# Python-side helper classes of a raw Bass transformer layer kernel: the object that carries shared buffers and input access patterns, and the semaphore helpers

A Trainium2 kernel in raw Bass, reviewed for correctness before it was run.

## The reference

~~~python
import numpy as np
import jax
import jax.numpy as jnp
def _softmax(x, axis=-1):
    return jax.nn.softmax(x, axis=axis)
def _gelu(x):
    return jax.nn.gelu(x, approximate=True)
def _silu(x):
    return jax.nn.silu(x)
def _sigmoid(x):
    return jax.nn.sigmoid(x)
def _layernorm(x, axis=-1, eps=1e-05):
    m = jnp.mean(x, axis=axis, keepdims=True)
    v = jnp.var(x, axis=axis, keepdims=True)
    return (x - m) / jnp.sqrt(v + eps)
def _scatter_add(tgt, idx, src, axis=0):
    return tgt.at[idx].add(src)
def _segment_sum(src, seg, n):
    return jax.ops.segment_sum(src, seg, n)
kernel_name = 'mk_lm_tower_d1_tok_ids1024_r4_4f51e9'
def setup_inputs(seed: int=0):
    np.random.seed(seed)
    _w = jnp.asarray
    def _rec_inputs():
        import jax
        import jax.numpy as jnp
        _rk = jax.random.key(seed)
        x = jax.random.randint(jax.random.fold_in(_rk, 1), (8, 256), 0, 200, jnp.int32)
        return x
    x = _rec_inputs()
    def _L0_tok_setup():
        import jax, jax.numpy as jnp
        import numpy as np
        NUM_LEVELS = 32
        SCALE = 0.15
        OPEN_TOKENS = jnp.array([40, 91, 123], dtype=jnp.int32)
        CLOSE_TOKENS = jnp.array([41, 93, 125], dtype=jnp.int32)
        def _compute_levels(token_ids, num_levels):
            is_open = (token_ids[..., None] == OPEN_TOKENS).any(-1)
            is_close = (token_ids[..., None] == CLOSE_TOKENS).any(-1)
            delta = is_open.astype(jnp.int32) - is_close.astype(jnp.int32)
            def step(lvl, d):
                lvl = jnp.clip(lvl + d, 0, num_levels - 1)
                return (lvl, lvl)
            init = jnp.zeros(token_ids.shape[0], dtype=jnp.int32)
            _, levels = jax.lax.scan(step, init, delta.T)
            return levels.T
        key = jax.random.key(seed)
        k1, k2 = jax.random.split(key)
        token_ids = jax.random.randint(k1, (8, 2048), 0, 200, dtype=jnp.int32)
        level_emb = jax.random.normal(k2, (NUM_LEVELS, 256), dtype=jnp.float32)
        return {'token_ids': token_ids, 'level_emb': level_emb}
    _L0_tok_all = _L0_tok_setup()
    _L0_tok_in = {k: v for k, v in _L0_tok_all.items() if k in ('level_emb',)}
    del _L0_tok_all
    def _L0_attn_setup():
        import jax, jax.numpy as jnp
        import numpy as np
        import math
        D_MODEL = 256
        NUM_HEADS = 16
        D_K = D_MODEL // NUM_HEADS
        MAX_LEN = 512
        B, S = (2, 256)
        key = jax.random.key(seed)
        ks = jax.random.split(key, 10)
        lin_scale = 1.0 / math.sqrt(D_MODEL)
        Wq = jax.random.uniform(ks[0], (D_MODEL, D_MODEL), jnp.float32, -lin_scale, lin_scale)
        Wk = jax.random.uniform(ks[1], (D_MODEL, D_MODEL), jnp.float32, -lin_scale, lin_scale)
        Wv = jax.random.uniform(ks[2], (D_MODEL, D_MODEL), jnp.float32, -lin_scale, lin_scale)
        Wo = jax.random.uniform(ks[3], (D_MODEL, D_MODEL), jnp.float32, -lin_scale, lin_scale)
        bq = jnp.zeros((D_MODEL,), jnp.float32)
        bk = jnp.zeros((D_MODEL,), jnp.float32)
        bv = jnp.zeros((D_MODEL,), jnp.float32)
        bo = jnp.zeros((D_MODEL,), jnp.float32)
        er_bound = math.sqrt(6.0 / (MAX_LEN + D_K))
        Er = jax.random.uniform(ks[4], (MAX_LEN, D_K), jnp.float32, -er_bound, er_bound)
        x = jax.random.normal(ks[5], (B, S, D_MODEL), jnp.float32)
        return {'x': x, 'Wq': Wq, 'bq': bq, 'Wk': Wk, 'bk': bk, 'Wv': Wv, 'bv': bv, 'Wo': Wo, 'bo': bo, 'Er': Er}
    _L0_attn_all = _L0_attn_setup()
    _L0_attn_in = {k: v for k, v in _L0_attn_all.items() if k in ('Wq', 'bq', 'Wk', 'bk', 'Wv', 'bv', 'Wo', 'bo', 'Er')}
    del _L0_attn_all
    def _L0_ffn_setup():
        import jax, jax.numpy as jnp
        import numpy as np
        D_MODEL = 256
        N_HEADS = 16
        D_HEAD = D_MODEL // N_HEADS
        N_EXPERTS = 8
        TOP_K = 2
        D_FF = 512
        EPS = 1e-06
        def rmsnorm(x, w):
            return x * jax.lax.rsqrt(jnp.mean(x * x, axis=-1, keepdims=True) + EPS) * w
        def swiglu(x, w_gate, w_up, w_down):
            return jax.nn.silu(x @ w_gate) * (x @ w_up) @ w_down
        key = jax.random.key(seed)
        ks = jax.random.split(key, 16)
        s = 0.02
        B, S = (2, 512)
        return {'X': jax.random.normal(ks[0], (B, S, D_MODEL), dtype=jnp.float32), 'norm1_w': jnp.ones((D_MODEL,), jnp.float32), 'norm2_w': jnp.ones((D_MODEL,), jnp.float32), 'wq': jax.random.normal(ks[1], (D_MODEL, D_MODEL), jnp.float32) * s, 'wk': jax.random.normal(ks[2], (D_MODEL, D_MODEL), jnp.float32) * s, 'wv': jax.random.normal(ks[3], (D_MODEL, D_MODEL), jnp.float32) * s, 'wo': jax.random.normal(ks[4], (D_MODEL, D_MODEL), jnp.float32) * s, 'router_w': jax.random.normal(ks[5], (D_MODEL, N_EXPERTS), jnp.float32) * s, 'sh_gate': jax.random.normal(ks[6], (D_MODEL, D_FF), jnp.float32) * s, 'sh_up': jax.random.normal(ks[7], (D_MODEL, D_FF), jnp.float32) * s, 'sh_down': jax.random.normal(ks[8], (D_FF, D_MODEL), jnp.float32) * s, 'e_gate': jax.random.normal(ks[9], (N_EXPERTS, D_MODEL, D_FF), jnp.float32) * s, 'e_up': jax.random.normal(ks[10], (N_EXPERTS, D_MODEL, D_FF), jnp.float32) * s, 'e_down': jax.random.normal(ks[11], (N_EXPERTS, D_FF, D_MODEL), jnp.float32) * s}
    _L0_ffn_all = _L0_ffn_setup()
    _L0_ffn_in = {k: v for k, v in _L0_ffn_all.items() if k in ('norm1_w', 'norm2_w', 'wq', 'wk', 'wv', 'wo', 'router_w', 'sh_gate', 'sh_up', 'sh_down', 'e_gate', 'e_up', 'e_down')}
    del _L0_ffn_all
    return {'x': x, 'L0_tok_level_emb': _L0_tok_in['level_emb'], 'L0_attn_Wq': _L0_attn_in['Wq'], 'L0_attn_bq': _L0_attn_in['bq'], 'L0_attn_Wk': _L0_attn_in['Wk'], 'L0_attn_bk': _L0_attn_in['bk'], 'L0_attn_Wv': _L0_attn_in['Wv'], 'L0_attn_bv': _L0_attn_in['bv'], 'L0_attn_Wo': _L0_attn_in['Wo'], 'L0_attn_bo': _L0_attn_in['bo'], 'L0_attn_Er': _L0_attn_in['Er'], 'L0_ffn_norm1_w': _L0_ffn_in['norm1_w'], 'L0_ffn_norm2_w': _L0_ffn_in['norm2_w'], 'L0_ffn_wq': _L0_ffn_in['wq'], 'L0_ffn_wk': _L0_ffn_in['wk'], 'L0_ffn_wv': _L0_ffn_in['wv'], 'L0_ffn_wo': _L0_ffn_in['wo'], 'L0_ffn_router_w': _L0_ffn_in['router_w'], 'L0_ffn_sh_gate': _L0_ffn_in['sh_gate'], 'L0_ffn_sh_up': _L0_ffn_in['sh_up'], 'L0_ffn_sh_down': _L0_ffn_in['sh_down'], 'L0_ffn_e_gate': _L0_ffn_in['e_gate'], 'L0_ffn_e_up': _L0_ffn_in['e_up'], 'L0_ffn_e_down': _L0_ffn_in['e_down']}
def reference(x, L0_tok_level_emb, L0_attn_Wq, L0_attn_bq, L0_attn_Wk, L0_attn_bk, L0_attn_Wv, L0_attn_bv, L0_attn_Wo, L0_attn_bo, L0_attn_Er, L0_ffn_norm1_w, L0_ffn_norm2_w, L0_ffn_wq, L0_ffn_wk, L0_ffn_wv, L0_ffn_wo, L0_ffn_router_w, L0_ffn_sh_gate, L0_ffn_sh_up, L0_ffn_sh_down, L0_ffn_e_gate, L0_ffn_e_up, L0_ffn_e_down):
    import jax
    import jax.numpy as jnp
    def _L0_tok_ref(token_ids, level_emb):
        import jax, jax.numpy as jnp
        import numpy as np
        NUM_LEVELS = 32
        SCALE = 0.15
        OPEN_TOKENS = jnp.array([40, 91, 123], dtype=jnp.int32)
        CLOSE_TOKENS = jnp.array([41, 93, 125], dtype=jnp.int32)
        def _compute_levels(token_ids, num_levels):
            is_open = (token_ids[..., None] == OPEN_TOKENS).any(-1)
            is_close = (token_ids[..., None] == CLOSE_TOKENS).any(-1)
            delta = is_open.astype(jnp.int32) - is_close.astype(jnp.int32)
            def step(lvl, d):
                lvl = jnp.clip(lvl + d, 0, num_levels - 1)
                return (lvl, lvl)
            init = jnp.zeros(token_ids.shape[0], dtype=jnp.int32)
            _, levels = jax.lax.scan(step, init, delta.T)
            return levels.T
        levels = _compute_levels(token_ids, NUM_LEVELS)
        hierarchy_pos = level_emb[levels]
        return hierarchy_pos * SCALE
    def _L0_attn_ref(x, Wq, bq, Wk, bk, Wv, bv, Wo, bo, Er):
        import jax, jax.numpy as jnp
        import numpy as np
        import math
        D_MODEL = 256
        NUM_HEADS = 16
        D_K = D_MODEL // NUM_HEADS
        MAX_LEN = 512
        B, S = (2, 256)
        Bsz, Slen, Dm = x.shape
        H, dk = (NUM_HEADS, D_K)
        def proj(W, b):
            y = jnp.einsum('bsd,ed->bse', x, W) + b
            return y.reshape(Bsz, Slen, H, dk).transpose(0, 2, 1, 3)
        Q = proj(Wq, bq)
        K = proj(Wk, bk)
        V = proj(Wv, bv)
        AC = jnp.einsum('bhid,bhjd->bhij', Q, K)
        rel_pos = jnp.arange(Slen - 1, -Slen, -1)
        idx = rel_pos + (Slen - 1)
        Er_emb = Er[idx]
        BD_full = jnp.einsum('bhid,md->bhim', Q, Er_emb)
        i_idx = jnp.arange(Slen)[:, None]
        m_idx = Slen - 1 - i_idx + jnp.arange(Slen)[None, :]
        BD = BD_full[:, :, i_idx, m_idx]
        scores = (AC + BD) / math.sqrt(dk)
        attn = jax.nn.softmax(scores, axis=-1)
        out = jnp.einsum('bhij,bhjd->bhid', attn, V)
        out = out.transpose(0, 2, 1, 3).reshape(Bsz, Slen, Dm)
        return jnp.einsum('bsd,ed->bse', out, Wo) + bo
    def _L0_ffn_ref(X, norm1_w, norm2_w, wq, wk, wv, wo, router_w, sh_gate, sh_up, sh_down, e_gate, e_up, e_down):
        import jax, jax.numpy as jnp
        import numpy as np
        D_MODEL = 256
        N_HEADS = 16
        D_HEAD = D_MODEL // N_HEADS
        N_EXPERTS = 8
        TOP_K = 2
        D_FF = 512
        EPS = 1e-06
        def rmsnorm(x, w):
            return x * jax.lax.rsqrt(jnp.mean(x * x, axis=-1, keepdims=True) + EPS) * w
        def swiglu(x, w_gate, w_up, w_down):
            return jax.nn.silu(x @ w_gate) * (x @ w_up) @ w_down
        B, S, d = X.shape
        scale = 1.0 / jnp.sqrt(jnp.asarray(D_HEAD, X.dtype))
        h = rmsnorm(X, norm1_w)
        q = (h @ wq).reshape(B, S, N_HEADS, D_HEAD)
        k = (h @ wk).reshape(B, S, N_HEADS, D_HEAD)
        v = (h @ wv).reshape(B, S, N_HEADS, D_HEAD)
        scores = jnp.einsum('bshd,bthd->bhst', q, k) * scale
        attn = jax.nn.softmax(scores, axis=-1)
        ctx = jnp.einsum('bhst,bthd->bshd', attn, v).reshape(B, S, d)
        X = X + ctx @ wo
        h2 = rmsnorm(X, norm2_w).reshape(B * S, d)
        logits = h2 @ router_w
        probs = jax.nn.softmax(logits, axis=-1)
        topw, topi = jax.lax.top_k(probs, TOP_K)
        topw = jax.nn.softmax(topw, axis=-1)
        combine = jnp.sum(jax.nn.one_hot(topi, N_EXPERTS, dtype=h2.dtype) * topw[..., None], axis=1)
        shared = swiglu(h2, sh_gate, sh_up, sh_down)
        gate = jnp.einsum('td,edf->etf', h2, e_gate)
        up = jnp.einsum('td,edf->etf', h2, e_up)
        eout = jnp.einsum('etf,efd->etd', jax.nn.silu(gate) * up, e_down)
        spec = jnp.einsum('etd,te->td', eout, combine)
        moe_out = (shared + spec).reshape(B, S, d)
        return X + moe_out
    h = _L0_tok_ref(x, L0_tok_level_emb)
    h = h + _L0_attn_ref(_layernorm(h, axis=-1), L0_attn_Wq, L0_attn_bq, L0_attn_Wk, L0_attn_bk, L0_attn_Wv, L0_attn_bv, L0_attn_Wo, L0_attn_bo, L0_attn_Er)
    h = h + _L0_ffn_ref(_layernorm(h, axis=-1), L0_ffn_norm1_w, L0_ffn_norm2_w, L0_ffn_wq, L0_ffn_wk, L0_ffn_wv, L0_ffn_wo, L0_ffn_router_w, L0_ffn_sh_gate, L0_ffn_sh_up, L0_ffn_sh_down, L0_ffn_e_gate, L0_ffn_e_up, L0_ffn_e_down)
    return h
_drawn_inputs = setup_inputs
def setup_inputs(seed=0):
    import zlib
    import numpy as np
    out = dict(_drawn_inputs(seed))
    spreads = {'L0_attn_bq': (0.0, 0.329),
     'L0_attn_bk': (0.0, 2.0),
     'L0_attn_bv': (0.0, 0.1),
     'L0_attn_bo': (0.0, 0.1),
     'L0_ffn_norm1_w': (1.0, 0.6),
     'L0_ffn_norm2_w': (1.0, 0.6)}
    factors = {'L0_attn_Er': 8.0,
     'L0_ffn_wq': 8.0,
     'L0_ffn_wk': 8.0,
     'L0_ffn_router_w': 4.582,
     'L0_ffn_e_gate': 3.769,
     'L0_ffn_e_up': 3.645,
     'L0_ffn_e_down': 3.78,
     'L0_ffn_sh_gate': 2.856,
     'L0_ffn_sh_down': 2.745}
    for name, (base, spread) in spreads.items():
        noise = np.random.default_rng([zlib.crc32(name.encode()), seed]).standard_normal(out[name].shape)
        drawn = base * np.exp(spread * noise) if base else spread * noise
        out[name] = jnp.asarray(drawn.astype(out[name].dtype))
    for name, factor in factors.items():
        out[name] = (out[name] * factor).astype(out[name].dtype)
    return out
~~~

## The kernel before

This version passed the check below.

Parts that the change does not touch are left out, as marked.

~~~python
import concourse.bass as bass
from concourse import mybir
from contextlib import ExitStack
from types import SimpleNamespace
F32 = mybir.dt.float32
F32R = mybir.dt.float32r
BF16 = mybir.dt.bfloat16
I32 = mybir.dt.int32
U32 = mybir.dt.uint32
ALU = mybir.AluOpType
ACT = mybir.ActivationFunctionType
AX = mybir.AxisListType
B, S, D = 8, 256, 256
T = B * S
H, DK = 16, 16
L = 32
E, F = 8, 512
P = 128
NT = T // P
DC = D // P
FC = F // P
QK_SCALE = 1.0 / DK ** 0.5
EMB_SCALE = 0.15
LN_EPS, RMS_EPS = 1e-5, 1e-6
LEFT = (0, 0, 1, 0, 2, 1)
RIGHT = (0, 1, 0, 2, 0, 1)
SLOTS = len(LEFT)
KP = SLOTS * DK
L3 = 3 * L
BP = 2
NPAIR = B // BP
QI = 16
STEPS = P // QI
COLS = BP * H * QI
PADV = 32
NG = H // 4
class Tally:
    def __init__(self, sem):
        self.sem, self.n = sem, 0
    def up(self, ins):
        ins.then_inc(self.sem, 1)
        self.n += 1
        return self.n
def names(n):
    return [str(i) for i in range(n)]
class Chain:
    def __init__(self, eng, sem):
        self.eng, self.sem, self.base, self.k, self.trip, self.per = eng, sem, 0, 0, None, 0
    def enter(self, trip, per):
        self.base, self.k, self.trip, self.per = self.base + self.k, 0, trip, per
    def leave(self, trips):
        assert self.k == self.per, self.k
        self.base, self.k, self.trip = self.base + trips * self.per, 0, None
    def __call__(self, ins, apart=None):
        ins.then_inc(self.sem, 1)
        self.k += 1
        done = self.base + self.k
        self.eng.wait_ge(self.sem, done if self.trip is None else self.trip * self.per + done)
        if apart is not None:
            self.eng.sem_inc(apart)
def build_program(nc, a, outs):
    ctx = ExitStack()
    with ctx:
        def sem(name):
            return ctx.enter_context(nc.semaphore(name))
        def kept(name, shape, dt):
            return ctx.enter_context(nc.sbuf_tensor(name, shape, dt))
        g = SimpleNamespace(sem=sem)
        g.ps = ctx.enter_context(nc.psum_tensor("ps", [P, 8, 512], F32))
        g.identF = kept("identF", [P, P], F32)
        g.identB = kept("identB", [P, P], BF16)
        g.negIB = kept("negIB", [P, P], BF16)
        g.qd = nc.dram_tensor("qk_parts", [2, 3, D, T], BF16, kind="Internal").ap()
        g.HS = kept("HS", [P, NT, D], F32)
        g.V2 = kept("V2", [P, NT, H, DK], F32)
        g.H2T = g.V2[:].rearrange("p t h d -> p (t h d)").rearrange("p (c t) -> p c t", c=DC)
        g.comb = kept("comb", [P, NT, E + 1], F32)
        with ExitStack() as mid:
            g.OT = mid.enter_context(nc.sbuf_tensor("OT", [P, NT, NG, P], F32))
            g.XS = mid.enter_context(nc.sbuf_tensor("XS", [P, NT, D], F32))
            with ExitStack() as low:
                def lo(name, shape, dt):
                    return low.enter_context(nc.sbuf_tensor(name, shape, dt))
                g.WoT = lo("WoT", [P, DC, D], F32)
                g.R3 = lo("R3", [L3, D], BF16)
                g.OH3 = lo("OH3", [L3, (NPAIR + 1) * BP * S], BF16)
                g.ErT = lo("ErT", [KP, 2 * S], BF16)
                g.QT = lo("QT", [L, H, KP], BF16)
                g.ACP = lo("ACP", [L, H, L3], BF16)
                g.V3 = lo("V3", [L3, D], BF16)
                tables(nc, g, a)
                level_attention(nc, g)
                project(nc, g, a)
            full_attention(nc, g)
            route(nc, g, a)
        experts(nc, g, a, outs)
def tables(nc, g, a):
    sem, ps = g.sem, g.ps
    s_in = [sem("in_" + n) for n in ("tok", "tab", "w", "er", "id")]
    s_dve, s_act, s_pool = sem("tab_dve"), sem("tab_act"), sem("tab_pool")
    s_lv, s_lvp, s_ln, s_xt, s_xtc, s_proj, s_sp, s_qkT, s_qkTc, s_ac, s_er, s_erT, s_idb, s_rs = (
        sem("tab_" + n) for n in "levels levelsB norm xT xTc proj split qkT qkTc ac er erT idb rstd".split())
    with ExitStack() as c:
        def sb(n, sh, dt):
            return c.enter_context(nc.sbuf_tensor("t_" + n, sh, dt))
        tok, tokf = sb("tok", [B, S], I32), sb("tokf", [B, S], F32)
        acc, Dl, nD, rD, zer, lev = (sb(n, [B, S], F32) for n in ("acc", "Dl", "nD", "rD", "zer", "lev"))
        sel, lvl = sb("sel", [B, B, L3], F32), sb("lvl", [L3, 1], F32)
        emb, xt, bo = sb("emb", [L, D], F32), sb("xt", [L, D], F32), sb("bo", [L, D], F32)
        st, mv, half = sb("st", [L, 6], F32), sb("mv", [L, 4], F32), sb("half", [L, 1], F32)
        xT = sb("xT", [P, DC, L], F32)
        W = sb("W", [P, 3, DC, D], F32)
        bias, tab = sb("bias", [L, 3, D], F32), sb("tab", [L, 3, D], F32)
        r1, r2 = sb("r1", [L, 3, D], F32), sb("r2", [L, 3, D], F32)
        parts = [sb("part" + i, [L, 3, D], BF16) for i in names(3)]
        KT = sb("KT", [L, H, KP], BF16)
        qkT = sb("qkT", [KP, 2, H, L], BF16)
        er, e1, e2 = sb("er", [P, 4, DK], F32), sb("e1", [P, 4, DK], F32), sb("e2", [P, 4, DK], F32)
        eparts = [sb("epart" + i, [P, 4, DK], BF16) for i in names(3)]
        EP = sb("EP", [P, 4, SLOTS, DK], BF16)
        ac, a1, a2 = sb("ac", [L, H, L], F32), sb("a1", [L, H, L], F32), sb("a2", [L, H, L], F32)
        rr, rr1, rr2 = sb("rr", [L, D], F32), sb("rr1", [L, D], F32), sb("rr2", [L, D], F32)
        psf = ps[:].rearrange("p a b -> p (a b)")
        with nc.Block() as block:
            @block.sync
            def _(sp):
                sp.dma_start(tok[:], a.x).then_inc(s_in[0], 16)
                sp.dma_start(sel[:], a.sel).then_inc(s_in[0], 16)
                sp.dma_start(lvl[:], a.lvl).then_inc(s_in[0], 16)
                sp.dma_start(er[:], a.er).then_inc(s_in[3], 16)
                sp.dma_start(g.WoT[:], a.WoT).then_inc(s_in[2], 16)
                sp.wait_ge(s_in[2], 64)
            @block.scalar
            def _(act):
                act.dma_start(emb[:], a.emb).then_inc(s_in[1], 16)
                act.dma_start(g.identF[:], a.ident).then_inc(s_in[4], 16)
                act.dma_start(bo[:], a.bo).then_inc(s_in[1], 16)
                act.dma_start(bias[:], a.bias).then_inc(s_in[1], 16)
                for n, w in enumerate((a.WqT, a.WkT, a.WvT)):
                    act.dma_start(W[:, n], w).then_inc(s_in[2], 16)
            @block.gpsimd
            def _(pool):
                nc.gpsimd.memset(half[:], -0.5).then_inc(s_pool, 1)
                pool.wait_ge(s_pool, 1)
                pool.wait_ge(s_ln, 1)
                nc.gpsimd.tensor_tensor(mv[:, 3:4], mv[:, 2:3], half[:], ALU.pow).then_inc(s_rs, 1)
            @block.vector
            def _(dve):
                do = Chain(dve, s_dve)
                V = nc.vector
                do(V.memset(zer[:], 0.0))
                dve.wait_ge(s_in[0], 48)
                do(V.tensor_copy(tokf[:], tok[:]))
                do(V.tensor_scalar(acc[:], tokf[:], 41.0, None, ALU.is_equal))
                for close in (93.0, 125.0):
                    do(V.scalar_tensor_tensor(acc[:], tokf[:], close, acc[:], ALU.is_equal, ALU.add))
                do(V.scalar_tensor_tensor(acc[:], tokf[:], 40.0, acc[:], ALU.is_equal, ALU.subtract))
                for opened in (91.0, 123.0):
                    do(V.scalar_tensor_tensor(acc[:], tokf[:], opened, acc[:], ALU.is_equal, ALU.add))
                do(V.tensor_tensor_scan(Dl[:], acc[:], zer[:], 0.0, ALU.add, ALU.add))
                do(V.tensor_scalar(nD[:], Dl[:], -1.0, None, ALU.mult))
                do(V.tensor_scalar(rD[:], Dl[:], -1.0, float(L - 1), ALU.mult, ALU.add))
                do(V.tensor_tensor_scan(acc[:], nD[:], rD[:], 0.0, ALU.max, ALU.min))
                V.tensor_tensor(lev[:], acc[:], Dl[:], ALU.add).then_inc(s_lv, 1)
                dve.wait_ge(s_in[1], 48)
                dve.wait_ge(s_in[4], 16)
                do(V.tensor_scalar(emb[:], emb[:], EMB_SCALE, None, ALU.mult))
                do(V.bn_stats(st[:], emb[:]))
# ... lines 169 to 250 left out
def level_attention(nc, g):
    sem, ps = g.sem, g.ps
    (s_built, s_evac, s_mx, s_tr, s_m, s_ready, s_exp, s_qp, s_qb, s_ap, s_ab, s_vp, s_vs, s_pv, s_ot, s_ms, s_apart) = (
        sem("la_" + n) for n in ("built evac halfmax turned max ready exp q_made q_kept a_made a_kept "
                                 "v_made v_kept pv out init apart").split())
    NS = 2 * STEPS
    UN = H // 2
    with ExitStack() as c:
        def sb(n, sh, dt):
            return c.enter_context(nc.sbuf_tensor("la_" + n, sh, dt))
        QB = sb("QB", [KP, 2, BP, H, P], BF16)
        AQ = sb("AQ", [L3, 2, BP, H, P], BF16)
        SA = sb("SA", [P, 2, COLS], BF16)
        SM = sb("SM", [P, 2, COLS], BF16)
        m = sb("m", [P, 2, 4], BF16)
        PT = sb("PT", [P, 2, 2, BP * H, P], F32)
        Vs = sb("Vs", [P, BP, 2, H, PADV], F32)
        OHq = g.OH3[0:L].rearrange("p (q b f i) -> p q b f i", b=BP, f=2, i=P)
        XT = ps[:, 4].bitcast(BF16)[:, 0:512]
        with nc.Block() as block:
# ... lines 271 to 276 left out
            def _(pe):
# ... lines 278 to 326 left out
                def weigh_values(pair, half, b):
                    pe.wait_ge(s_exp, pair * NS + (half + 1) * STEPS)
                    pe.wait_ge(s_vs, pair * BP + BP + 1)
                    pe.wait_ge(s_ot, pair * 4 + half * 2 + b + 1)
                    for grp in range(NG):
                        for jh in range(2):
                            for k in range(4):
# ... lines 334 to 349 left out
                                make_unit(pair + half, 1 - half, u, pair * (2 * UN) + UN + half * UN + u)
                        if n + 1 < NS:
                            if k == STEPS - 1:
                                pe.wait_ge(s_qb, pair * (2 * UN) + 2 * UN + 1)
                                pe.wait_ge(s_ab, pair * (2 * UN) + 2 * UN + 1)
                            build(pair, n + 1)
                        turn(pair, n)
                        if n < BP:
                            make_values(pair, n)
                        if n in (STEPS + 1, STEPS + 4):
                            weigh_values(pair, 0, n == STEPS + 4)
                        subtract_max(pair, n)
                    for b in range(BP):
                        weigh_values(pair, 1, b)
            @block.scalar
            def _(act):
                def keep_unit(half, u, made):
                    act.wait_ge(s_ap, made)
                    nc.scalar.activation(AQ[:, half, :, 2 * u:2 * u + 2], ps[0:L3, 7].rearrange("p (h b i) -> p b h i", h=2, b=BP),
                                         ACT.Copy).then_inc(s_ab, 1)
                def copy_half(pair, n):
                    act.wait_ge(s_built, pair * NS + n + 1)
                    nc.scalar.activation(SA[:, n % 2], ps[:, 2 * (n % 2)], ACT.Copy).then_inc(s_evac, 1)
                nc.scalar.activation(AQ[0:1, 0, 0, 0, 0:1], g.identF[0:1, 0:1], ACT.Copy).then_inc(s_ab, 1)
                nc.scalar.activation(Vs[0:1, 0, 0, 0, 0:1], g.identF[0:1, 0:1], ACT.Copy).then_inc(s_vs, 1)
                act.wait_ge(s_vs, 1)
                act.wait_ge(s_ab, 1)
                for u in range(UN):
                    keep_unit(0, u, u + 1)
                with act.Fori(0, NPAIR) as pair:
                    copy_half(pair, 0)
                    for n in range(NS):
                        half, k = divmod(n, STEPS)
                        if k < UN - 1:
                            for u in ((0, 1) if k == 0 else (k + 1,)):
                                keep_unit(1 - half, u, pair * (2 * UN) + UN + half * UN + u + 1)
                        if n + 1 < NS:
                            copy_half(pair, n + 1)
                        if n < BP:
                            act.wait_ge(s_vp, pair * BP + n + 1)
                            nc.scalar.activation(Vs[:, n, :, :, 0:DK], ps[:, 5].rearrange("p (j h d) -> p j h d", j=2, h=H),
                                                 ACT.Copy).then_inc(s_vs, 1)
                        act.wait_ge(s_ready, pair * NS + n + 1)
                        nc.scalar.activation(PT[:, half, :, :, k * QI:(k + 1) * QI],
                                             ps[:, 2 * (n % 2):2 * (n % 2) + 2].rearrange("p j (h i) -> p j h i", i=QI),
                                             ACT.Exp, scale=QK_SCALE).then_inc(s_exp, 1)
            @block.vector
            def _(dve):
                def keep_unit(half, u, made):
                    dve.wait_ge(s_qp, made)
                    nc.vector.tensor_copy(QB[:, half, :, 2 * u:2 * u + 2], ps[0:KP, 6].rearrange("p (h b i) -> p b h i", h=2, b=BP)
                                          ).then_inc(s_qb, 1)
                def keep_out(pair, half, b):
                    dve.wait_ge(s_pv, pair * 4 + half * 2 + b + 1)
                    nc.vector.tensor_copy(g.OT[:, bass.ds(pair * 4 + b * 2 + half, 1)], ps[:, 5].rearrange("p (o g i) -> p o g i", o=1, g=NG)
                                          ).then_inc(s_ot, 1)
                nc.vector.memset(QB[0:1, 0, 0, 0, 0:1], 0.0).then_inc(s_qb, 1)
                nc.vector.memset(g.OT[0:1, 0, 0, 0:1], 0.0).then_inc(s_ot, 1)
                dve.wait_ge(s_qb, 1)
                dve.wait_ge(s_ot, 1)
                for u in range(UN):
                    keep_unit(0, u, u + 1)
                with dve.Fori(0, NPAIR) as pair:
                    for n in range(NS):
                        half, k = divmod(n, STEPS)
                        if k < UN - 1:
                            for u in ((0, 1) if k == 0 else (k + 1,)):
                                keep_unit(1 - half, u, pair * (2 * UN) + UN + half * UN + u + 1)
                        dve.wait_ge(s_evac, pair * NS + n + 1)
                        nc.vector.tensor_tensor(SM[:, n % 2], ps[:, 2 * (n % 2) + 1], SA[:, n % 2], ALU.max).then_inc(s_mx, 1)
                        dve.wait_ge(s_tr, pair * NS + n + 1)
                        nc.vector.reduce_max(m[:, n % 2], XT.rearrange("p (q j) -> p q j", q=4), AX.X).then_inc(s_m, 1)
                        if n in (STEPS + 2, STEPS + 5):
                            keep_out(pair, 0, int(n == STEPS + 5))
                    for b in range(BP):
                        keep_out(pair, 1, b)
GT = 4
GN = NT // GT
def pe_turn_heads(nc, pe, g, s, t):
    pe.wait_ge(s.ots, t + 1)
    for k in range(GT):
        for grp in range(NG):
            last = nc.tensor.transpose(g.ps[:, k, grp * P:(grp + 1) * P], s.OTs[:, k, grp], g.identF[:])
    last.then_inc(s.rows, 1)
    pe.wait_ge(s.at, t + 1)
    for k in range(GT):
        for c in range(DC):
            last = nc.tensor.transpose(g.ps[:, 4 + c, k * P:(k + 1) * P], s.AT[:, k, c * P:(c + 1) * P], g.identF[:])
    last.then_inc(s.att, 1)
def dve_divide_heads(nc, dve, g, s, t):
    nc.vector.tensor_copy(s.OTs[:], g.OT[:, bass.ds(t * GT, GT)]).then_inc(s.ots, 1)
    dve.wait_ge(s.rows, t + 1)
    rows = g.ps[:, 0:4].rearrange("p k (h d) -> p (k h) d", d=PADV)
    nc.vector.reciprocal(s.rec[:], rows[:, :, DK]).then_inc(s.recip, 1)
    dve.wait_ge(s.recip, t + 1)
    nc.vector.tensor_tensor(s.AT[:].rearrange("p k (h d) -> p (k h) d", d=DK), rows[:, :, 0:DK],
                            s.rec[:].unsqueeze(2).to_broadcast([P, GT * H, DK]), ALU.mult).then_inc(s.at, 1)
def head_buffers(g, c, nc, tag):
    def sb(n, sh):
        return c.enter_context(nc.sbuf_tensor(tag + n, sh, F32))
    return SimpleNamespace(OTs=sb("OTs", [P, GT, NG, P]), AT=sb("AT", [P, GT, D]), ATT=sb("ATT", [P, DC, GT * P]), rec=sb("rec", [P, GT * H]),
                           **{n: g.sem(tag + n) for n in ("ots", "rows", "recip", "at", "att", "attc")})
def project(nc, g, a):
    sem, ps = g.sem, g.ps
    (s_h, s_hs, s_var, s_rs, s_x, s_ms, s_r2, s_hn, s_ht, s_htc, s_q, s_hi, s_r1, s_mi, s_lo, s_moved, s_v, s_vk, s_dv, s_half, s_apart) = (
        sem("pj_" + n) for n in ("h hs var rs x ms r2 hn ht htc q hi r1 mid lo moved v vkept dve half apart").split())
    with ExitStack() as c:
        def sb(n, sh, dt):
            return c.enter_context(nc.sbuf_tensor("pj_" + n, sh, dt))
        s = head_buffers(g, c, nc, "pj_")
        st, mv, half = sb("st", [P, GT, 6], F32), sb("mv", [P, GT, 8], F32), sb("half", [P, GT], F32)
        hn, hT = sb("hn", [P, GT, D], F32), sb("hT", [P, DC, GT * P], F32)
        w1 = sb("w1", [P, D], F32)
        W = sb("W", [P, 3, DC, D], F32)
        r1 = sb("r1", [P, 2, DC, GT * P], F32)
        parts = sb("parts", [P, 2, 3, DC, GT * P], BF16)
        qd = g.qd.rearrange("k a (m p) t -> k p a m t", p=P)
        with nc.Block() as block:
            @block.sync
            def _(sp):
                for n, w in enumerate((a.wq, a.wk, a.wv)):
                    sp.dma_start(W[:, n], w).then_inc(s_moved, 16)
                sp.dma_start(w1[:], a.w1).then_inc(s_moved, 16)
                with sp.Fori(0, GN) as t:
                    for k in range(2):
                        sp.wait_ge(s_lo, t * 2 + k + 1)
                        for part in range(3):
                            sp.dma_start(qd[k, :, part, :, bass.ds(t * (GT * P), GT * P)], parts[:, k, part]).then_inc(s_moved, 16)
                sp.wait_ge(s_moved, 64 + GN * 96)
            @block.gpsimd
            def _(pool):
                nc.gpsimd.memset(half[:], -0.5).then_inc(s_half, 1)
                pool.wait_ge(s_half, 1)
                with pool.Fori(0, GN) as t:
                    pool.wait_ge(s_var, t + 1)
                    nc.gpsimd.tensor_tensor(mv[:, :, 3], mv[:, :, 2], half[:], ALU.pow).then_inc(s_rs, 1)
                    pool.wait_ge(s_ms, t + 1)
                    nc.gpsimd.tensor_tensor(mv[:, :, 5], mv[:, :, 4], half[:], ALU.pow).then_inc(s_r2, 1)
            @block.tensor
            def _(pe):
                mm = nc.tensor.matmul
                pe.wait_ge(s_moved, 64)
                with pe.Fori(0, GN) as t:
                    pe_turn_heads(nc, pe, g, s, t)
                    pe.wait_ge(s.attc, t + 1)
                    for k in range(GT):
                        out = ps[:, k // 2, (k % 2) * D:(k % 2 + 1) * D]
                        for cc in range(DC):
                            mm(out, s.ATT[:, cc, k * P:(k + 1) * P], g.WoT[:, cc], start=cc == 0, stop=False)
                        last = mm(out, g.OH3[:, bass.ds(t * (GT * P) + k * P, P)], g.R3[:], start=False, stop=True)
                    last.then_inc(s_h, 1)
                    pe.wait_ge(s_hn, GT * (t + 1))
                    for k in range(GT):
                        for cc in range(DC):
                            last = nc.tensor.transpose(ps[:, 2 + cc, k * P:(k + 1) * P], hn[:, k, cc * P:(cc + 1) * P], g.identF[:])
                    last.then_inc(s_ht, 1)
                    pe.wait_ge(s_htc, t + 1)
                    for n in range(2):
                        for m in range(DC):
                            for cc in range(DC):
                                last = mm(ps[:, 4 + 2 * n + m], W[:, n, cc, m * P:(m + 1) * P], hT[:, cc], start=cc == 0, stop=cc == DC - 1)
                        last.then_inc(s_q, 1)
                    for k in range(GT):
                        for cc in range(DC):
                            last = mm(ps[:, k // 2, (k % 2) * D:(k % 2 + 1) * D], hT[:, cc, k * P:(k + 1) * P], W[:, 2, cc], start=cc == 0, stop=cc == DC - 1)
                    last.then_inc(s_v, 1)
                    pe.wait_ge(s_vk, t + 1)
                    pe.wait_ge(s_lo, 2 * t + 2)
            @block.scalar
            def _(act):
                def copy(out, in_):
                    return nc.scalar.activation(out, in_, ACT.Copy)
                with act.Fori(0, GN) as t:
                    act.wait_ge(s.att, t + 1)
                    copy(s.ATT[:], ps[:, 4:6]).then_inc(s.attc, 1)
                    act.wait_ge(s_h, t + 1)
                    copy(g.HS[:, bass.ds(t * GT, GT)], ps[:, 0:2].rearrange("p a (k d) -> p (a k) d", d=D)).then_inc(s_hs, 1)
                    act.wait_ge(s_ht, t + 1)
                    copy(hT[:], ps[:, 2:4]).then_inc(s_htc, 1)
                    act.wait_ge(s_moved, t * 96 + 64)
                    for n in range(2):
                        act.wait_ge(s_q, 2 * t + n + 1)
                        copy(parts[:, n, 0], ps[:, 4 + 2 * n:6 + 2 * n]).then_inc(s_hi, 1)
                    act.wait_ge(s_v, t + 1)
                    copy(g.V2[:, bass.ds(t * GT, GT), :, 0:DK], ps[:, 0:2].rearrange("p a (k h d) -> p (a k) h d", h=H, d=DK)).then_inc(s_vk, 1)
                    for n in range(2):
                        act.wait_ge(s_r1, 2 * t + n + 1)
                        copy(parts[:, n, 1], r1[:, n]).then_inc(s_mi, 1)
            @block.vector
            def _(dve):
                V = nc.vector
                do = Chain(dve, s_dv)
                with dve.Fori(0, GN) as t:
                    do.enter(t, 2 + 2 * GT)
                    dve_divide_heads(nc, dve, g, s, t)
                    dve.wait_ge(s_hs, t + 1)
                    for k in range(GT):
                        do(V.bn_stats(st[:, k], g.HS[:, bass.ds(t * GT + k, 1)].rearrange("p o d -> p (o d)")), s_apart)
                        do(V.bn_aggr(mv[:, k, 0:2], st[:, k]))
                    V.tensor_scalar(mv[:, :, 2], mv[:, :, 1], LN_EPS, None, ALU.add).then_inc(s_var, 1)
                    dve.wait_ge(s_rs, t + 1)
# ... lines 551 to 568 left out
def full_attention(nc, g):
    sem, ps = g.sem, g.ps
    (s_sc, s_max, s_lg, s_exp, s_pv, s_ot, s_vs, s_pad) = (sem("fa_" + n) for n in "scores max less exp pv out values pad".split())
    s_ld = [sem("fa_load" + n) for n in names(2)]
    HP = H // 2
    with ExitStack() as c:
        def sb(n, sh, dt):
            return c.enter_context(nc.sbuf_tensor("fa_" + n, sh, dt))
        QK = sb("QK", [KP, 2, 2, H, S], BF16)
        m = sb("m", [P, 2, H, 2], BF16)
        PT = sb("PT", [P, 2, 4, 2, S], F32)
# ... lines 580 to 582 left out
        with nc.Block() as block:
# ... lines 584 to 596 left out
            def _(pe):
# ... lines 598 to 631 left out
                with pe.Fori(0, B // 2) as t:
                    for par in range(2):
# ... lines 634 to 638 left out
                        for hp in range(HP):
# ... lines 640 to 643 left out
                            if hp % 2 == 0 and hp:
                                weigh(b, par, hp // 2 - 1)
                        weigh(b, par, NG - 1)
            @block.gpsimd
            def _(pool):
# ... lines 649 to 652 left out
            def _(act):
                with act.Fori(0, B // 2) as t:
                    for par in range(2):
                        b = 2 * t + par
                        nc.scalar.activation(Vs[:, par, :, :, 0:DK], g.V2[:, bass.ds(2 * b, 2)], ACT.Copy).then_inc(s_vs, 1)
                        for hp in range(HP):
                            act.wait_ge(s_lg, b * HP + hp + 1)
                            if hp >= 4:
                                act.wait_ge(s_pv, b * NG + hp // 2 - 1)
                            grp, k = hp // 2, 2 * (hp % 2)
                            nc.scalar.activation(PT[:, grp % 2, k:k + 2], ps[:, 2 + 2 * (hp % 2):4 + 2 * (hp % 2)].rearrange("p k (j i) -> p k j i", j=2),
                                                 ACT.Exp, scale=QK_SCALE).then_inc(s_exp, 1)
            @block.vector
            def _(dve):
                def keep_out(b, x):
                    dve.wait_ge(s_pv, b * NG + 2 * x + 2)
                    nc.vector.tensor_copy(g.OT[:, bass.ds(2 * b, 2), 2 * x:2 * x + 2], ps[:, 6 + x].rearrange("p (g f i) -> p f g i", g=2, f=2)
                                          ).then_inc(s_ot, 1)
# ... lines 671 to 682 left out
def route(nc, g, a):
    sem, ps = g.sem, g.ps
    (s_in, s_h, s_x2, s_var, s_r2, s_hn, s_ht, s_htc, s_h2, s_lg, s_d, s_e, s_d2, s_e2, s_dv, s_half, s_done, s_apart) = (
        sem("rt_" + n) for n in "in h x2 var r2 hn ht htc h2 logits diff exp diff2 exp2 dve half done apart".split())
    with ExitStack() as c:
        def sb(n, sh, dt):
            return c.enter_context(nc.sbuf_tensor("rt_" + n, sh, dt))
# ... lines 690 to 696 left out
        with nc.Block() as block:
# ... lines 698 to 709 left out
            def _(pe):
                mm = nc.tensor.matmul
                pe.wait_ge(s_in, 64)
                with pe.Fori(0, GN) as t:
                    pe_turn_heads(nc, pe, g, s, t)
                    pe.wait_ge(s.attc, t + 1)
                    for k in range(GT):
                        for cc in range(DC):
                            last = mm(ps[:, k // 2, (k % 2) * D:(k % 2 + 1) * D], s.ATT[:, cc, k * P:(k + 1) * P], W[:, cc],
                                      start=cc == 0, stop=cc == DC - 1)
                    last.then_inc(s_h, 1)
# ... lines 721 to 732 left out
            def _(act):
                act.wait_ge(s_in, 64)
                with act.Fori(0, GN) as t:
                    act.wait_ge(s.att, t + 1)
                    nc.scalar.activation(s.ATT[:], ps[:, 4:6], ACT.Copy).then_inc(s.attc, 1)
                    act.wait_ge(s_ht, t + 1)
                    nc.scalar.activation(hT[:], ps[:, 2:4], ACT.Copy).then_inc(s_htc, 1)
# ... lines 740 to 746 left out
            def _(dve):
                V = nc.vector
# ... lines 749 to 790 left out
def experts(nc, g, a, outs):
    sem, ps = g.sem, g.ps
    s_hid, s_sil, s_act_, s_y, s_acc, s_out = (sem("ex_" + n) for n in "hidden silu act y acc out".split())
    s_w = [sem("ex_w" + n) for n in names(2)]
    NE = E + 1
    with ExitStack() as c:
        def sb(n, sh, dt):
            return c.enter_context(nc.sbuf_tensor("ex_" + n, sh, dt))
        WG, WU, WD = sb("WG", [P, 2, DC, F], F32), sb("WU", [P, 2, DC, F], F32), sb("WD", [P, 2, FC, D], F32)
        sil, hid = sb("sil", [P, 2, 512], F32), sb("hid", [P, 2, FC, 512], F32)
        rounds = [(e, tg) for e in range(NE) for tg in range(4)]
        with nc.Block() as block:
            @block.sync
            def _(sp):
                for e in range(NE):
                    if e >= 2:
                        sp.wait_ge(s_y, 4 * (e - 1))
                    for o, i in ((WG, a.sh_gate if e == E else a.e_gate[e]), (WU, a.sh_up if e == E else a.e_up[e]), (WD, a.sh_down if e == E else a.e_down[e])):
                        sp.dma_start(o[:, e % 2], i.rearrange("(c p) f -> p c f", p=P)).then_inc(s_w[e % 2], 16)
                sp.wait_ge(s_acc, len(rounds))
                sp.dma_start(outs.rearrange("(t p) d -> p t d", p=P), g.HS[:]).then_inc(s_out, 16)
                sp.wait_ge(s_out, 16)
            @block.tensor
            def _(pe):
                mm = nc.tensor.matmul
                def up(r):
                    e, tg = rounds[r]
                    if tg == 0:
                        pe.wait_ge(s_w[e % 2], 48 * (e // 2 + 1))
                    for f in range(FC):
                        n = r * FC + f
                        if n >= 2:
                            pe.wait_ge(s_act_, n - 1)
                        for w, bk in ((WG, 2 * (n % 2)), (WU, 2 * (n % 2) + 1)):
                            for cc in range(DC):
                                last = mm(ps[:, bk], w[:, e % 2, cc, f * P:(f + 1) * P], g.H2T[:, cc, tg * 512:(tg + 1) * 512], start=cc == 0, stop=cc == 1)
                        last.then_inc(s_hid, 1)
                def down(r):
                    e, tg = rounds[r]
                    pe.wait_ge(s_act_, FC * (r + 1))
                    if r >= 2:
                        pe.wait_ge(s_acc, r - 1)
                    for k in range(4):
                        for f in range(FC):
                            last = mm(ps[:, 4 + 2 * (r % 2) + k // 2, (k % 2) * D:(k % 2 + 1) * D], hid[:, r % 2, f, k * P:(k + 1) * P], WD[:, e % 2, f], start=f == 0, stop=f == 3)
                    last.then_inc(s_y, 1)
                for r in range(len(rounds)):
                    up(r)
                    if r:
                        down(r - 1)
                down(len(rounds) - 1)
            @block.scalar
            def _(act):
                for n in range(len(rounds) * FC):
                    act.wait_ge(s_hid, n + 1)
                    if n >= 2:
                        act.wait_ge(s_act_, n - 1)
                    nc.scalar.activation(sil[:, n % 2], ps[:, 2 * (n % 2)], ACT.Silu).then_inc(s_sil, 1)
            @block.vector
            def _(dve):
                def acc(r):
                    e, tg = rounds[r]
                    dve.wait_ge(s_y, r + 1)
                    if r >= 4:
                        dve.wait_ge(s_acc, r - 3)
                    for k in range(4):
                        tile = 4 * tg + k
                        last = nc.vector.scalar_tensor_tensor(g.HS[:, tile], ps[:, 4 + 2 * (r % 2) + k // 2, (k % 2) * D:(k % 2 + 1) * D],
                                                              g.comb[:, tile, e:e + 1], g.HS[:, tile], ALU.mult, ALU.add)
                    last.then_inc(s_acc, 1)
                for r in range(len(rounds)):
                    for f in range(FC):
                        n = r * FC + f
                        dve.wait_ge(s_sil, n + 1)
                        nc.vector.tensor_tensor(hid[:, r % 2, f], ps[:, 2 * (n % 2) + 1], sil[:, n % 2], ALU.mult).then_inc(s_act_, 1)
                    if r:
                        acc(r - 1)
                acc(len(rounds) - 1)
def kernel(**inputs):
    import numpy as np
    import concourse.bacc as bacc
    from concourse.bass_utils import run_bass_kernel_spmd
    def given(name):
        return np.asarray(inputs[name])
    def rows(w):
        return np.ascontiguousarray(w.reshape(DC, P, -1).transpose(1, 0, 2))
    sel = np.zeros((B, B, L3), np.float32)
    sel[np.arange(B), np.arange(B)] = 1
    arrays = dict(
        x=given("x"), sel=sel, lvl=(np.arange(L3) % L).astype(np.float32)[:, None].copy(),
        iota=np.ascontiguousarray(np.broadcast_to(np.arange(E, dtype=np.float32), (P, E))),
        er=np.ascontiguousarray(given("L0_attn_Er")[::-1].reshape(4, P, DK).transpose(1, 0, 2)), emb=given("L0_tok_level_emb"),
        ident=np.eye(P, dtype=np.float32), bo=np.ascontiguousarray(np.broadcast_to(given("L0_attn_bo"), (L, D))),
        bias=np.ascontiguousarray(np.broadcast_to(np.stack([given("L0_attn_b" + k) for k in "qkv"]), (L, 3, D))),
        w1=np.ascontiguousarray(np.broadcast_to(given("L0_ffn_norm1_w"), (P, D))),
        w2=np.ascontiguousarray(np.broadcast_to(given("L0_ffn_norm2_w"), (P, D))),
        **{k + "T": rows(given("L0_attn_" + k).T) for k in ("Wq", "Wk", "Wv", "Wo")},
        **{k: rows(given("L0_ffn_" + k)) for k in ("wq", "wk", "wv", "wo")},
        rw=rows(given("L0_ffn_router_w")),
        **{k: given("L0_ffn_" + k) for k in ("sh_gate", "sh_up", "sh_down", "e_gate", "e_up", "e_down")})
    nc = bacc.Bacc("TRN2", target_bir_lowering=False, num_devices=1)
    aps = {n: nc.dram_tensor("in_" + n, v.shape, mybir.dt.from_np(v.dtype), kind="ExternalInput").ap() for n, v in arrays.items()}
    out = nc.dram_tensor("out", [T, D], F32, kind="ExternalOutput").ap()
    build_program(nc, SimpleNamespace(**aps), out)
    r = run_bass_kernel_spmd(nc, [{"in_" + n: v for n, v in arrays.items()}], core_ids=[0])
    return r.results[0]["out"].reshape(B, S, D)
~~~

## The change

The edit tidies the Python scaffolding around the kernel. A small local class, `Named`, takes the place of `types.SimpleNamespace` for the shared state `g`, for the buffers from `head_buffers` and for the DRAM access patterns passed to `build_program`. The `Tally` counter class goes, leaving `Chain` as the semaphore helper. The instruction streams, buffers, semaphores and arithmetic are meant to stay as they were.

~~~diff
--- before.py
+++ after.py
@@ -1,8 +1,7 @@
 import concourse.bass as bass
 from concourse import mybir
 from contextlib import ExitStack
-from types import SimpleNamespace
 F32 = mybir.dt.float32
 F32R = mybir.dt.float32r
 BF16 = mybir.dt.bfloat16
 I32 = mybir.dt.int32
@@ -33,15 +32,11 @@
 STEPS = P // QI
 COLS = BP * H * QI
 PADV = 32
 NG = H // 4
-class Tally:
-    def __init__(self, sem):
-        self.sem, self.n = sem, 0
-    def up(self, ins):
-        ins.then_inc(self.sem, 1)
-        self.n += 1
-        return self.n
+class Named:
+    def __init__(self, **held):
+        self.__dict__.update(held)
 def names(n):
     return [str(i) for i in range(n)]
 class Chain:
     def __init__(self, eng, sem):
@@ -64,9 +59,9 @@
         def sem(name):
             return ctx.enter_context(nc.semaphore(name))
         def kept(name, shape, dt):
             return ctx.enter_context(nc.sbuf_tensor(name, shape, dt))
-        g = SimpleNamespace(sem=sem)
+        g = Named(sem=sem)
         g.ps = ctx.enter_context(nc.psum_tensor("ps", [P, 8, 512], F32))
         g.identF = kept("identF", [P, P], F32)
         g.identB = kept("identB", [P, P], BF16)
         g.negIB = kept("negIB", [P, P], BF16)
@@ -446,9 +441,9 @@
                             s.rec[:].unsqueeze(2).to_broadcast([P, GT * H, DK]), ALU.mult).then_inc(s.at, 1)
 def head_buffers(g, c, nc, tag):
     def sb(n, sh):
         return c.enter_context(nc.sbuf_tensor(tag + n, sh, F32))
-    return SimpleNamespace(OTs=sb("OTs", [P, GT, NG, P]), AT=sb("AT", [P, GT, D]), ATT=sb("ATT", [P, DC, GT * P]), rec=sb("rec", [P, GT * H]),
+    return Named(OTs=sb("OTs", [P, GT, NG, P]), AT=sb("AT", [P, GT, D]), ATT=sb("ATT", [P, DC, GT * P]), rec=sb("rec", [P, GT * H]),
                            **{n: g.sem(tag + n) for n in ("ots", "rows", "recip", "at", "att", "attc")})
 def project(nc, g, a):
     sem, ps = g.sem, g.ps
     (s_h, s_hs, s_var, s_rs, s_x, s_ms, s_r2, s_hn, s_ht, s_htc, s_q, s_hi, s_r1, s_mi, s_lo, s_moved, s_v, s_vk, s_dv, s_half, s_apart) = (
@@ -890,7 +885,7 @@
         **{k: given("L0_ffn_" + k) for k in ("sh_gate", "sh_up", "sh_down", "e_gate", "e_up", "e_down")})
     nc = bacc.Bacc("TRN2", target_bir_lowering=False, num_devices=1)
     aps = {n: nc.dram_tensor("in_" + n, v.shape, mybir.dt.from_np(v.dtype), kind="ExternalInput").ap() for n, v in arrays.items()}
     out = nc.dram_tensor("out", [T, D], F32, kind="ExternalOutput").ap()
-    build_program(nc, SimpleNamespace(**aps), out)
+    build_program(nc, Named(**aps), out)
     r = run_bass_kernel_spmd(nc, [{"in_" + n: v for n, v in arrays.items()}], core_ids=[0])
     return r.results[0]["out"].reshape(B, S, D)
~~~

## The check

The check is the build for the chip, then a run in the instruction-level simulator with its race detector on. The run must end, and the outputs must be finite and agree with the reference within bounds. The ways it can end:

A. it passes
B. a data race: two accesses to the same memory (SBUF, PSUM or DRAM) that nothing orders, a PSUM bank conflict among them
C. a semaphore race: a wait that different increments can meet, or an increment or clear that is not ordered with a wait and can change what the wait sees
D. deadlock or hang: instructions wait on each other for ever, whether the build finds the cycle, the simulator stops, or the run times out
E. NaN or inf turns up in an output or on the way
F. wrong values: finite, but they differ from the reference by more than the check allows
G. a read of memory that was never written or still holds another tile's data, or an access out of bounds
H. the build refuses the kernel: no space, an operand or instruction that the hardware rules do not allow, or a check of the builder such as low-precision accumulation
I. the chip stops the program with an error

## The review, before the run

The change runs only at trace time. The question is whether the traced program is the same as before, and whether tracing still completes.

**Holder semantics.** `Named.__init__` does `self.__dict__.update(held)`.
- Later assignments such as `g.ps = ...`, `g.qd = ...` and `g.OT = ...` create ordinary instance attributes, since there is no `__slots__`.
- `g.sem` is a function stored on the instance, so it is not bound as a method. `g.sem(tag + n)` still calls `sem(name)` with one argument.
- No visible code compares, prints or iterates over a namespace.

**Keyword collisions.** `Named(**aps)` fails only if a key is `self`. The keys are `x, sel, lvl, iota, er, emb, ident, bo, bias, w1, w2`, the four transposed attention weights, `wq wk wv wo`, `rw` and the expert weights. None collides. In `head_buffers` the explicit keys `OTs, AT, ATT, rec` do not overlap `ots, rows, recip, at, att, attc`, because case differs.

**Attribute coverage.** The visible reads `a.x`, `a.sel`, `a.lvl`, `a.er`, `a.WoT`, `a.bias`, `a.WqT`, `a.wq`, `a.w1`, `a.sh_gate` and `a.e_down` all have keys in `arrays`. `g.WoT`, `g.R3`, `g.OH3` and the rest are set by assignment before `tables` runs.

**Allocation order.** Keyword arguments in `head_buffers` are evaluated in the same order: four SBUF tensors, then six semaphores. SBUF addresses and semaphore numbers therefore do not move. Lifetimes still belong to `ExitStack`, not to the holder.

**Semaphore counts.** `Chain` is unchanged.
- `tables`: `s_in[2]` gets `WoT` plus three weights, 4 × 16 = 64, matching `sp.wait_ge(s_in[2], 64)`. `s_in[0]` and `s_in[1]` each get three DMAs, 48.
- `project`: four loads give 64. Each of the GN = 4 trips adds 2 × 3 × 16 = 96, matching `64 + GN * 96`.
- `project` chain: the visible part spends 2·GT = 8 increments of `2 + 2 * GT`; the other two fall in unchanged omitted lines.
- `experts`: three loads per expert give 48, matching `48 * (e // 2 + 1)` on two alternating semaphores. There are 36 rounds, 36 increments of `s_acc`, and a final wait on `len(rounds)`.

**PSUM and buffer reuse.** No matmul flag, bank index or wait is edited. For example, `down` still waits `s_acc >= r - 1` before reusing the bank pair `4 + 2 * (r % 2)`. The orderings that passed the race detector are unchanged.

**Numerics and uninitialised memory.** No instruction, dtype, scale or memset differs. The padded columns of `Vs` and the BF16 splits keep their code.

**Least trusted place: the removed names.** A surviving use of `Tally` or `SimpleNamespace` in an omitted region would raise `NameError` while tracing.
- All three visible uses of `SimpleNamespace` are replaced: `g`, `head_buffers` and the call of `build_program`.
- No visible code constructs a `Tally` or calls `.up(`. The visible streams write `then_inc` directly or go through `Chain`.
- The omitted stretches, notably lines 169 to 250 in `tables`, cannot be inspected for `Tally`. That stretch holds the rest of a straight-line table build, where a running count could be useful.
- Hunk offsets add up: −1 for the import, then −7 + 3 for the classes, giving −5 at every later hunk. There is no hidden edit.
- The visible vector code in `tables` already uses `Chain(dve, s_dve)`, and the other streams shown spell out counts, which fits `Tally` being dead code.

Since every instruction stays the same if tracing completes, the race, hang and value letters carry only residual weight.

Chances: A 93%, B 1%, C 0.5%, D 0.5%, E 0.3%, F 0.7%, G 0.5%, H 3%, I 0.5%.

Forecast: A

## The result

The version passed the check.

## Which parts matter

Each of these was run through the same check:

- the change without its part at lines 4 to 4 (from `from types import SimpleNamespace`) of the kernel before: passed the check

## Why

The change touches only Python that runs while the program is traced. It holds if tracing completes and every engine call receives the same operands in the same order. The version passed, so tracing completed.

**The removed names.** Three uses of `SimpleNamespace` are printed, and all three become `Named`: `g = Named(sem=sem)`, the `return Named(OTs=...` in `head_buffers`, and `build_program(nc, Named(**aps), out)`. One left behind would have raised `NameError` during tracing, because its import is gone. A surviving `Tally(...)` would have done the same. The pass shows that no line executed in tracing, printed or left out, still needed either name. It says nothing of a line that tracing never reaches.

**The import.** The same change with `from types import SimpleNamespace` kept also passed. The two runs together show that removing the import neither helps nor hurts, so the new class does all the work of the old one.

**A function held as an attribute.** `self.__dict__.update(held)` stores on the instance. `g.sem` therefore stays a plain function, and `g.sem(tag + n)` passes one argument to `sem(name)`. Had the values been placed on the class, `g.sem` would have become a bound method and the call would have passed two arguments. That variant was not run.

**Late assignment.** `g.ps`, `g.qd`, `g.OT` and `g.WoT` are assigned after construction. The class has no `__slots__` and no guard, so each becomes an ordinary attribute. A frozen holder would have failed at `g.ps = ...`. Not run.

**Keys.** `Named.__init__` names its first parameter `self`, so a key `self` would collide. The keys of `arrays` contain none. In `head_buffers` the buffer names `OTs, AT, ATT, rec` and the semaphore names `ots, rows, recip, at, att, attc` differ, by letter case in some pairs. Lowercasing `AT` would have given a duplicate keyword for `at`, a `TypeError` during tracing, when `project` calls `head_buffers`. Not run.

**Allocation and lifetime.** The keyword arguments keep their order: four SBUF tensors, then six semaphores. The SBUF and PSUM tensors and the semaphores are entered on `ExitStack` objects, so replacing the holder frees nothing early.

**Semaphores and banks.** `Chain` is unchanged, and the diff changes no wait, matmul flag or bank index. The one increment it removes is the `then_inc` inside `Tally.up`, which no line executed in tracing needed. In `project`, four loads give 64, and each of four trips adds 2 × 3 × 16 = 96, which matches `sp.wait_ge(s_moved, 64 + GN * 96)`. In `experts`, 9 × 4 = 36 rounds raise `s_acc` 36 times, which matches `sp.wait_ge(s_acc, len(rounds))`. The orderings that passed before stand for the same reason.

The evidence does not settle whether the traced instructions are identical one for one. Both kernels passed, and the printed code gives no way for them to differ, but no comparison of the two programs is shown.

## On a chip

No chip run is shown for either version; the diff itself gives a chip nothing new to do, so whatever was open for the kernel before is still open. One such matter is accuracy: the Trainium skill's page "ScalarE: Activation LUTs" reports `Exp` measured off by up to 165 ULP on trn2 for inputs in [1,2), and nothing shown says whether the simulator models that error.

## The review in hindsight

The forecast was right. The deciding step was to treat the edit as trace-time Python and ask two things: whether the holder behaves the same, and whether any removed name survives. The review settled the first by noting that `g.sem` is "a function stored on the instance, so it is not bound as a method" and that late assignments work without `__slots__`.

For the second it found all three printed uses of `SimpleNamespace` replaced and no printed line that constructs a `Tally`. It named the left-out stretches, "notably lines 169 to 250 in `tables`", as a place it could not inspect, and gave a build failure 3%. The pass closes that doubt for every line tracing reaches.

Its hunk arithmetic also holds: −1 for the import and −7 + 3 for the classes give the −5 seen in `@@ -64,9 +59,9 @@`.

The counts for `tables`, `project` and `experts` are correct but could not decide this change, because none of them was edited.

## What to carry to other kernels

When a change touches only trace-time Python, ask first whether tracing still completes and whether each engine call gets the same operands. Search the whole file for every removed name, left-out regions included. For a replaced attribute holder, check where values are stored, whether later assignment works, whether a stored function becomes bound, and whether any key collides with a parameter. Check as well that no allocation, wait or instruction line moved, and run the changed kernel through the check again.
